# A change to a kernel

A Trainium2 kernel in raw Bass. Each change is traced through the code before it is run; then its result is given, and at the end why.

## The inputs

From the reference program:

~~~python
kernel_name = 'mk_gnn_preln_d2_gnn_r8_1e8d78'
~~~

The reference program's inputs, by name, type and shape:

~~~text
x: float32 [3750, 256]
src: int32 [120000]
dst: int32 [120000]
edge_type_8: int32 [120000]
L0_gnn_conv_weights: float32 [8, 4, 256, 64]
L0_gnn_attn_l: float32 [8, 4, 64]
L0_gnn_attn_r: float32 [8, 4, 64]
L0_gnn_h_bias: float32 [256]
L1_gnn_basis: float32 [4, 256, 256]
L1_gnn_comp: float32 [8, 4]
L1_gnn_loop_w: float32 [256, 256]
L1_gnn_h_bias: float32 [256]
L1_gnn_ln_gamma: float32 [256]
L1_gnn_ln_beta: float32 [256]
~~~

## The kernel

This version passes the check below. Parts that the changes do not touch are left out, as marked.

~~~python
from contextlib import ExitStack
import concourse.bass as bass
import numpy as np
from concourse import mybir
N, E, D, NREL, NH, HD = 3750, 120000, 256, 8, 4, 64
NB = 30
TAIL = N - (NB - 1) * 128
PAIRS = (E + NB * 255) // 256
CH = 2 * PAIRS
G = 32
KT = -(-CH // 128)
PAD = KT * 128 - CH
GROUPS = [(PAD, G - PAD)] + [(k, G) for k in range(G, KT * 128, G)]
SLOTS = E // 128 + NB
TWOS = (SLOTS - NB) // 2 * 2
END1 = G + TWOS
GROUPS1 = [(k, min(G, END1 - k)) for k in range(0, END1, G)]
UNITS = [(k, 1) for k in range(G - (SLOTS - TWOS), G)] + [(k, 2) for k in range(G, END1, 2)]
ENT = 2 * NB + 3
ENDS = [(3 * i, 3 * i + 3, 3 * i + 4, 3 * i + 5, 3 * i + 6) for i in range(8)] + [
    (24, 26, 27, 28, 29), (26, 27, 29, 29, None), (27, NB, 30, None, None)]
ER, EC = 125, 960
PARTS = (slice(0, 112), slice(112, ER))
EP = E + 128
ROW0 = D + NH
WIDE = NREL * (ROW0 + NH)
CW = 424
FAR = 1048576.0
NEG = -1e30
CUT = 1e31
BIG = float(2.0**100)
F32, I32, BF16, FR = mybir.dt.float32, mybir.dt.int32, mybir.dt.bfloat16, mybir.dt.float32r
UPPER = -4096
ND = 5
CUTS = 15
SIGNS = 21
TURN = 23
ALU = mybir.AluOpType
ACT = mybir.ActivationFunctionType
AX = mybir.AxisListType.X
VE, SE, SYE = mybir.EngineType.DVE, mybir.EngineType.Activation, mybir.EngineType.SP
def program(nc, x, src, dst, et, w0, al, ar, hb0, basis, comp, loopw, hb1, gam, bet, out):
    tab0 = nc.dram_tensor("tab0", [NB * 128 * NREL, ROW0], F32).ap()
    tab1 = nc.dram_tensor("tab1", [NB * 128 * NREL, D], F32).ap()
    w1d = nc.dram_tensor("w1d", [128, 2, 2048], F32).ap()
    xn = nc.dram_tensor("xn", [NB, 128, D], F32).ap()
    tab1p = tab1.rearrange("(q r) f -> q (r f)", r=NREL)
    sdst = nc.dram_tensor("sdst", [EP, 1], F32).ap()
    skey = nc.dram_tensor("skey", [EP, 1], F32).ap()
    okey = nc.dram_tensor("okey", [E], F32).ap()
    place = nc.dram_tensor("place", [N, 1], F32).ap()
    dlt = nc.dram_tensor("dlt", [KT * 128, 128], BF16).ap()
    typ = nc.dram_tensor("typ", [KT * 128, 128], BF16).ap()
    qd = nc.dram_tensor("qd", [KT * 128, 127], F32).ap()
    maskd = nc.dram_tensor("maskd", [6, KT, 4, 4, G], F32).ap()
    rtot = nc.dram_tensor("rtot", [ER], F32).ap()
    ctx = ExitStack()
    with ctx:
        def sb(name, shape, dt=F32):
            return ctx.enter_context(nc.sbuf_tensor(name, shape, dt))
        def sem(name):
            return ctx.enter_context(nc.semaphore(name))
        def over(name, shape, dt, at):
            return nc.alloc_sbuf_tensor_at(name, shape, dt, offset=at)[tuple(slice(None) for _ in shape)]
        X = sb("X", [128, NB, D])
        acc_at = nc.sbuf_base
        x_at = acc_at - 4 * NB * D
        ACC = sb("ACC", [128, NB * ROW0])
        z_at = nc.sbuf_base
        Z = sb("Z", [128, 2 * G * ROW0])
        FE = Z.rearrange("p (s k f) -> p s k f", s=2, f=ROW0)
        STF = Z[:, 0:2 * NREL * ROW0].rearrange("p (s n) -> p s n", s=2)
        ST = Z[:, 0:2 * NREL * ROW0].rearrange("p (s r f) -> p s r f", s=2, f=ROW0)
        z0 = 2 * NREL * ROW0
        W0 = Z[:, z0:z0 + 4096].rearrange("p (c n) -> p c n", c=2)
        BAS = Z[:, z0 + 4096:z0 + 6144].rearrange("p (c b o) -> p c b o", c=2, b=4)
        PRD = Z[:, z0 + 6144:z0 + 8192]
        oh_at = nc.sbuf_base
        OHZ = sb("OHZ", [128, 2 * G * 128])
        OH = OHZ.rearrange("p (s k d) -> p s k d", s=2, d=128)
        ERB = ACC[:, 6656:6656 + NB * 32]
        DLB = OHZ[:, G * 128:].bitcast(BF16).rearrange("p (s k e) -> p s k e", s=2, e=128)
        ALR = (OHZ[:, 4800:6848], Z[:, z0 + 4096:z0 + 6144])
        DN, SN, TN, KN, JN = (OHZ[0:ER, EC * i:EC * (i + 1)] for i in range(5))
        TK = OHZ[:, 4800:5824].rearrange("p (t e) -> p t e", e=128)
        TL = OHZ[:, 5824:6848].rearrange("p (t e) -> p t e", e=128)
        H = OHZ[:, 6848:7360].rearrange("p (s f) -> p s f", s=2)
        MR = OHZ[0:48, 7360:7872].rearrange("p (g h k) -> p g h k", g=4, h=4)
# ... lines 89 to 91 left out
        DL = sb("DL", [128, KT * 128], BF16)
        KI = sb("KI", [128, KT * 128], I32)
        td_at = nc.sbuf_base
        TD = sb("TD", [128, KT, 128])
        TY = TD[:, :, :].rearrange("p t e -> p (t e)").bitcast(BF16).rearrange("p (s c) -> p s c", s=2)
        iob = sb("iob", [128, 128])
        IDX = sb("IDX", [128, 130])
        before, ident, after = IDX[:, 0:128], IDX[:, 1:129], IDX[:, 2:130]
# ... lines 100 to 107 left out
        WH = over("wh0", [128, 2, WIDE], FR, acc_at)
        WX = over("wx0", [128, 2, WIDE], FR, z_at + 4 * z0 + 32768)
        HX = over("hx0", [128, 2, 2, 256], FR, acc_at + 8 * WIDE)
        W1 = over("w1", [128, 2, 2048], F32, x_at)
        ST1 = over("st1", [128, 4, 512], F32, x_at + 16384)
        XB = over("xb", [128, 2, D], F32, x_at + 24576)
        HT = over("ht", [128, 2, 128], F32, x_at + 26624)
        LWS = over("lws", [128, 2, D], F32, x_at + 27648)
        HB0 = over("hb0s", [128, D], F32, x_at + 29696)
        HB1 = over("hb1s", [1, D], F32, wex_at)
        HXA = over("hxa", [128, 2, ND, 256], FR, dl_at)
        ELB = sb("ELB", [128, ND, 32])
        MT = ACC[:, 5632:7680]
# ... lines 121 to 152 left out
        ERM = sb("ERM", [128, 1024])
        TLB = ERM[:, 0:512].bitcast(BF16).rearrange("p (t e) -> p t e", e=128)
        TYB = ERM[:, 512:1024].bitcast(BF16).rearrange("p (t e) -> p t e", e=128)
        ERG = sb("ERG", [128, G // 2, 96], BF16)
        TI = OHZ[:, 1920:2944].bitcast(I32).rearrange("p (t e) -> p t e", e=128)
# ... lines 158 to 164 left out
        TDF = TD[:, :, :].rearrange("p t e -> p (t e)")
# ... lines 166 to 169 left out
        EV = sb("EV", [128, G * 4])
        E2 = sb("E2", [128, G * 4])
        QQ = sb("QQ", [128, 129])
        FW = sb("FW", [128, 128])
        BW = sb("BW", [128, 128])
        MX = sb("MX", [128, 128])
        ZR = sb("ZR", [128, 128])
        EX = sb("EX", [128, 128])
        PK = sb("PK", [128, 2])
        RV = sb("RV", [1, 2, 128])
        MK = sb("MK", [1, 6, 128])
        MA = sb("MA", [128, 6, KT])
        MB = sb("MB", [128, 4, KT])
        MC = sb("MC", [128, 2, KT])
        sf = sb("sf", [1, 128])
        tb = sb("tb", [1, 128])
        CF = sb("CF", [1, 2, 128])
        CC = sb("CC", [128, 2])
# ... lines 188 to 199 left out
        PB = [ctx.enter_context(nc.psum_tensor(f"PB{i}", [128, 512], F32)) for i in range(8)]
# ... lines 201 to 203 left out
        def sort_if_needed(e):
# ... lines 205 to 207 left out
            def hold(s, to):
                e.wait_ge(s, to)
                e.sem_inc(q_1, 1)
            def chain(s, base):
                done = [0]
                def link(ins):
                    ins.then_inc(s, 1)
                    done[0] += 1
                    hold(s, base + done[0])
                return link, done
            def total(link, to):
                w = 64
                while w:
                    link(e.tensor_tensor(tree[:, 0:w], tree[:, 0:w], tree[:, w:2 * w], ALU.add))
                    w //= 2
                link(e.tensor_copy(to, tree[:, 0:1]))
            def piece(i, second):
                link, done = chain(q_c[second], i * (28 if second else 26))
                e.dma_start(di, dst[bass.ds(i * ER, ER)].rearrange("(p o) -> p o", o=1)).then_inc(q_l[second], 16)
                e.dma_start(dr, dst[bass.ds(i * ER, ER)].rearrange("(o q) -> o q", o=1).to_broadcast([ER, ER]))\
# ... lines 228 to 254 left out
                hold(q_s[second], (i + 1) * 16)
                assert done[0] == (28 if second else 26), done
            with e.If(e.value_load(flag[0:1, 0:1], min_val=0, max_val=E) > 0):
                link, done = chain(q_a, 0)
                link(e.memset(drf, -1.0))
                link(e.memset(lower, 1.0))
# ... lines 261 to 293 left out
        s_key, s_pad, s_minus, s_cn, s_cs, s_flag = (sem(f"s_{n}") for n in ("key", "pad", "minus", "cn", "cs", "flag"))
        s_off, s_bkc, s_bt, s_blk, s_loc, s_pt, s_kt = (sem(f"s_{n}") for n in ("off", "bkc", "bt", "blk", "loc", "pt", "kt"))
        s_m, s_w1p, s_er, s_dp, s_nx, s_mt, s_mr = (sem(f"s_{n}") for n in ("m", "w1p", "er", "dp", "nx", "mt", "mr"))
        s_sc, s_ty, s_es, s_oh, s_pick, s_eg = (sem(f"s_{n}") for n in ("sc", "ty", "es", "oh", "pick", "eg"))
        s_e2, s_et, s_pk, s_row, s_cf, s_cc = (sem(f"s_{n}") for n in ("e2", "et", "pk", "row", "cf", "cc"))
        s_z, s_fx, s_mx, s_zr, s_xr, s_wt, s_fm1, s_ff, s_ef = (
            sem(f"s_{n}") for n in ("z", "fx", "mx", "zr", "xr", "wt", "fm1", "ff", "ef"))
        s_sr, s_pair, s_add, s_acc, s_o1, s_ge, s_pl = (
            sem(f"s_{n}") for n in ("sr", "pair", "add", "acc", "o1", "ge", "pl"))
        s_sg = sem("s_sg")
        o_dve, o_act, o_pool = (sem(f"o_{n}") for n in ("dve", "act", "pool"))
# ... lines 305 to 328 left out
        NG = len(GROUPS)
        full = (NB - 1) * 128
        XS = ((0, 2), (2, 6), (6, 14), (14, 22), (22, NB - 1))
        NORMS = [(0, 2), (2, 6)] + [(a, a + 3) for a in range(6, NB, 3)]
        NPAIR = CH // 2
        NUNIT = len(UNITS)
        FIN = 11
        def x_of(k):
            return next((i for i, (a, b) in enumerate(XS) if k < b), len(XS))
        def norm_of(b):
            return next(i for i, (a, c) in enumerate(NORMS) if b < c) + 1
        def hx_of(b, i):
            return HXA[:, i, b, :] if b < ND else HX[:, i, b % 2, :]
        def product_no(b, j):
            if b < ND:
                return 4 * b + j + 1 if j < 4 else 4 * ND + b + 1
            return 5 * b + j + 1
        def reuses_hx(b):
            return b >= ND + 2
        def pair_no(g, q):
            return (GROUPS[g][0] - PAD) // 2 + q
        def units_before(k):
            return sum(a < k for a, n in UNITS)
        def units_of(g):
            k0, n = GROUPS1[g]
            return range(units_before(k0), units_before(k0 + n))
        def quarters(g):
            return -(-GROUPS[g][1] // 8)
        def batch_no(g, c):
            return sum(quarters(i) for i in range(g)) + c // 8
        def halves(g):
            return 2 if GROUPS[g][1] > 4 else 1
        def scored(g, half):
            return sum(halves(i) for i in range(g)) + half + 1
        def all_scored(g):
            return scored(g, halves(g) - 1)
        def mask_loads(g):
            return 1 if GROUPS[g][1] == G else 4
        def added_in_turn(g):
            return 0 if GROUPS[g][1] <= 8 else 9 if g == NG - 1 else 4
        def cuts(g):
            return (6, 10, 14) if g == NG - 1 else (5, 8, 11)
        def landed(layer, g, k):
            if layer == 0:
                return d_fe[g % 2][0], sum(16 * GROUPS[i][1] for i in range(g % 2, g + 1, 2))
            before = sum(16 * GROUPS[i][1] for i in range(g % 2, NG, 2)) if k == 0 else 0
            return d_fe[g % 2][k], before + sum(16 * (part(i, c) == k) for i in range(g % 2, g + 1, 2) for c in range(GROUPS1[i][1])
                                               if not absent(GROUPS1[i][0] + c))
        def part(g, c):
            return c // 4 if g == len(GROUPS1) - 1 else c // 8
        def absent(k):
            return k < UNITS[0][0]
        def rows0(g):
            return FE[:, g % 2, 0:GROUPS[g][1], :]
        def rows1(g, k):
            return FE[:, g % 2, k, 0:D]
        def added_by(g):
            return NPAIR + units_before(GROUPS1[g][0] + GROUPS1[g][1])
        def finished_in(g):
            return g - 4
        def product_of(r, j):
            return 5 * NB + 5 * r + j + 1
        def moved(r, j):
            return 3 * NB + 4 * r + j + 1
        def quarter_bank(j):
            return PB[2 + j % 2]
        def block_rows(e, engine, r, t):
            if r == NB - 1:
                return t[full:full + min(128, t.shape[0] - full)]
            at = nc.values_load_multi_w_load_instructions(
                nbi[0:1, r:r + 1], engines=[engine], min_val=0, max_val=(NB - 2) * 128, skip_runtime_bounds_check_because=
                "the table of ranks holds the numbers of blocks 0 to NB - 2, times 128")[1]
            return t[bass.ds(at[0], 128)]
        class Order:
            def __init__(self, own):
                self.own, self.count, self.past = own, {}, []
            def of(self, s=None):
                s = s or self.own
                self.count[s.num] = n = self.count.get(s.num, 0) + 1
                self.past = [(s, n), *self.past[:1]]
                return s, 1
            def last(self, k=1):
                return self.past[k - 1]
        def head_rows(n):
            return (lambda t: t.rearrange("p (h k) -> p h k", h=4),
                    lambda t: t.rearrange("p (h k) -> p h k", h=4)[:, :, 0],
                    lambda t: t.rearrange("p (h k) -> p h k", h=4)[:, :, n - 1])
        cgv, g0, m0, fz, fe, fm = (g4[:, i, :] for i in range(6))
        rings = (6, 7, 1, 0), (6, 7, 1, 2, 3)
        def bank(p):
            return PB[rings[0][p % 4] if p < NPAIR else rings[1][(p - NPAIR) % 5]]
        def features(t, j):
            return t[:, 2 * ROW0 * j:2 * ROW0 * (j + 1)].rearrange("p (r f) -> p r f", f=ROW0)[:, :, 0:D]
        def two(t):
            return t.rearrange("p (r f) -> p r f", f=D)
        def heads(t):
            return t[:, :, 0:NREL * ROW0].rearrange("p c (r f) -> p c r f", f=ROW0)[:, :, :, D:ROW0]
        def stores(b):
            return 16 * (b // 2)
        def by_chunk(t):
            return t.rearrange("(t p) -> p t", p=128)
        ctx.enter_context(nc.allow_non_contiguous_dma(reason="columns of at most 125 words"))
        block = ctx.enter_context(nc.Block())
        @block.sync
        def _(sp):
            def load_x(i):
                a, b = XS[i]
                sp.dma_start(X[:, a:b, :], x[a * 128:b * 128, :].rearrange("(b p) f -> p b f", p=128)).then_inc(d_x[i], 16)
            load_x(0)
            for j in range(4):
                n = slice(512 * j, 512 * j + 512)
                sp.dma_start(W0[:, :, n], w0.rearrange("(c p) n -> p c n", p=128)[:, :, n]).then_inc(d_w[j], 16)
            load_x(1)
            for a, t in enumerate((al, ar)):
                sp.dma_start(ALR[a], t.rearrange("(o r) h d -> o (r h d)", o=1).to_broadcast([128, 2048])).then_inc(d_a[a], 16)
# ... lines 444 to 508 left out
            def load_targets(g):
                k0, n = GROUPS[g]
                sp.dma_start(DLB[:, g % 2, 0:n, :].rearrange("p k e -> p (k e)"),
                             dlt[k0:k0 + n, :].rearrange("(o k) e -> o (k e)", o=1).to_broadcast([128, n * 128])
                             ).then_inc(d_dlb[g % 2], 16)
            def load_types(g):
                k0, n = GROUPS[g]
                a = -(-n // 8)
                sp.dma_start(TY[0:32 * a, g % 2, 0:128 * n // a],
                             typ[k0:k0 + n, :].rearrange("(a k) e -> a (k e)", a=a).unsqueeze(1).to_broadcast([a, 32, 128 * n // a])
                             ).then_inc(d_ty[g % 2], 16)
            def load_masks(g):
                k0, n = GROUPS[g]
                w = 4 // mask_loads(g)
                for h in range(0, 4, w):
                    sp.dma_start(MK[:, :, n * h:n * h + n * w],
                                 maskd[:, k0 // 128, k0 % 128 // G, h:h + w, k0 % G:k0 % G + n].rearrange("(o i) h k -> o i (h k)", o=1)).then_inc(d_gm, 16)
            def load_steps(g):
                k0, n = GROUPS[g]
                sp.dma_start(QQ[0:4 * n, 1:128],
                             qd[k0:k0 + n, :].unsqueeze(0).to_broadcast([4, n, 127])).then_inc(d_gq, 16)
# ... lines 530 to 540 left out
            def load_block(r):
                if r > 1:
                    sp.wait_ge(s_h, NB + r - 1)
                    sp.wait_ge(d_xn[r % 2], 16 * (r // 2))
                t = block_rows(sp, SYE, r, x)
                sp.dma_start(XB[0:t.shape[0], r % 2, :], t).then_inc(d_xb[r % 2], 16)
            def store_block(r):
                sp.wait_ge(s_xn, r + 1)
                sp.dma_start(xn[r], XB[:, r % 2, :]).then_inc(d_xn[r % 2], 16)
            def store_table(r):
                t = block_rows(sp, SYE, r, tab1p)
                for j in range(4):
                    sp.wait_ge(s_ev, moved(r, j))
                    sp.dma_start(t[:, 512 * j:512 * j + 512], ST1[:, j, :]).then_inc(d_st[j], 16)
# ... lines 555 to 568 left out
            for g in range(NG):
# ... lines 570 to 579 left out
                r = finished_in(g)
                if 0 <= r and g < NG - 1:
                    store_block(r)
                    if r:
# ... lines 584 to 610 left out
        def _(pool):
# ... lines 612 to 653 left out
            def relation_weights(c, relations):
                for r in relations:
                    w = (PRD, W0[:, 0, :])[c][:, 256 * r:256 * r + 256]
                    pool.tensor_scalar(w, BAS[:, c, 0, :], cmp_[:, 4 * r:4 * r + 1], None, ALU.mult).then_inc(*o.of())
                    for b in range(1, 4):
                        pool.wait_ge(*o.last())
                        pool.tensor_scalar(MT[:, 512:768], BAS[:, c, b, :], cmp_[:, 4 * r + b:4 * r + b + 1],
                                           None, ALU.mult).then_inc(*o.of())
                        pool.wait_ge(*o.last())
                        pool.tensor_tensor(w, w, MT[:, 512:768], ALU.add).then_inc(
                            *o.of(s_w1p if r == NREL - 1 and b == 3 else None))
            relation_weights(0, range(NREL))
            relation_weights(1, range(5))
# ... lines 667 to 676 left out
            def fetch(layer, g, tab, width):
                k0, n = (GROUPS, GROUPS1)[layer][g]
                for k in range(n):
                    if layer == 0 and g >= 2:
                        if k == 0:
                            pool.wait_ge(s_es, g)
                        elif k == 8:
                            pool.wait_ge(s_pair, min(pair_no(g - 2, 8), pair_no(g - 1, 0)))
                        elif k == 16:
                            pool.wait_ge(s_pair, pair_no(g - 1, 0))
                        elif k == 24:
                            pool.wait_ge(s_sc, scored(g, 0))
                    if layer and k % 8 == 0 and g >= 2:
                        pool.wait_ge(s_pair, NPAIR + units_before(k0 - 2 * G + k + (16 if g == len(GROUPS1) - 1 else 8)))
                    if layer and absent(k0 + k):
                        continue
                    at = bass.IndirectOffsetOnAxis(ap=KI[:, k0 + k:k0 + k + 1], axis=0)
# ... lines 694 to 696 left out
            pool.wait_ge(s_ev, 3 * NB)
            pool.wait_ge(s_kt, KT)
            pool.wait_ge(d_el, 16 * ND)
            pool.wait_ge(d_w1, 32)
# ... lines 701 to 710 left out
            pool.tensor_tensor(TD[:, :, :], TD[:, :, :], lo1[:, :].unsqueeze(2).to_broadcast([128, KT, 128]),
                               ALU.subtract).then_inc(*o.of(s_loc))
            pool.wait_ge(s_kt, KT + 4)
            pool.tensor_copy(KI[:, :], TDF).then_inc(*o.of(s_loc))
            for j in range(4):
                pool.wait_ge(d_st[j], 16 * NB)
            pool.wait_ge(s_loc, 5)
            for g in range(len(GROUPS1)):
                fetch(1, g, tab1, D)
        @block.vector
        def _(dv):
# ... lines 722 to 735 left out
            def norm_scale(a, b, no):
                dv.wait_ge(*o.last())
                dv.tensor_scalar(ve[:, a:b], mv[:, a:b, 1], 1e-5, None, ALU.add).then_inc(*o.of(s_ve))
                dv.wait_ge(s_sd, no)
                dv.reciprocal(rs[:, a:b], sd[:, a:b]).then_inc(*o.of())
                dv.wait_ge(*o.last())
                dv.scalar_tensor_tensor(nmr[:, a:b], mv[:, a:b, 0], -1.0, rs[:, a:b], ALU.mult,
                                        ALU.mult).then_inc(*o.of(s_nm))
            def first_stats(k):
                dv.wait_ge(d_x[x_of(k)], 16)
                dv.wait_ge(*o.last(2))
                dv.bn_stats(st6[:, k, :], X[:, k, :]).then_inc(*o.of())
                dv.wait_ge(*o.last())
                dv.bn_aggr(mv[:, k, :], st6[:, k, :]).then_inc(*o.of())
            def first_norm(i):
                a, b = NORMS[i]
                for k in range(a, b):
                    first_stats(k)
                norm_scale(a, b, i + 1)
            def split(raw, rest, tmp):
                dv.wait_ge(*o.last())
                dv.tensor_scalar(tmp.bitcast(I32), raw.bitcast(I32), UPPER, None, ALU.bitwise_and).then_inc(*o.of(s_wm))
                dv.wait_ge(*o.last())
                dv.tensor_tensor(rest, raw, tmp, ALU.subtract).then_inc(*o.of(s_wx))
            def flat(t):
                return t.rearrange("p c n -> p (c n)")
# ... lines 762 to 774 left out
            def fold(i):
                a, c, u = i // 4, i // 2 % 2, i % 2
                n, w = slice(1024 * u, 1024 * u + 1024), 32 * a + 16 * u
                dv.wait_ge(s_fm, i + 1)
                dv.wait_ge(*o.last(2))
                dv.tensor_reduce(wel[:, c, w:w + 16], PRD[:, n].rearrange("p (n d) -> p n d", d=HD), AX,
                                 ALU.add).then_inc(*o.of(s_fr))
            def first_columns(b):
                s = b % 2
                dv.wait_ge(s_mm, product_no(b, 0))
                if b > 1:
                    dv.wait_ge(d_tab[s], stores(b))
                dv.wait_ge(*o.last(2))
                if b >= ND:
                    dv.tensor_copy(STF[:, s, 0:CW], PB[0][:, 0:CW]).then_inc(*o.of(s_e0))
                else:
                    dv.tensor_copy(ST[:, s, 0:2, 0:D], PB[0][:, :].rearrange("p (r f) -> p r f", r=2)).then_inc(*o.of(s_e0))
            def units_first():
                def on(ins):
                    ins.then_inc(*o.of())
                    dv.wait_ge(*o.last())
                def over_chunks(t):
                    return t.unsqueeze(1).to_broadcast([128, KT, ENT])
# ... lines 798 to 807 left out
                on(dv.tensor_scalar(inc[:, :], inc[:, :], float(TWOS), None, ALU.min))
                on(dv.tensor_scalar(bse[:, :], bse[:, :], float(TWOS), None, ALU.min))
                on(dv.tensor_scalar(end61[:, twos], inc[:, :], float(G), None, ALU.add))
                on(dv.tensor_tensor(nbf[:, :], inc[:, :], bse[:, :], ALU.subtract))
# ... lines 812 to 833 left out
                on(dv.scalar_tensor_tensor(off1[:, :], kid[:, :], 128.0, off1[:, :], ALU.mult, ALU.add))
                on(dv.tensor_scalar(off1[:, :], off1[:, :], float(E), None, ALU.min))
                on(dv.tensor_copy(offi1[:, :], off1[:, :]))
                on(dv.tensor_tensor(t61, over_chunks(iob[:, 0:ENT]), of_chunk, ALU.is_equal))
# ... lines 838 to 850 left out
                def on(ins):
                    ins.then_inc(*o.of())
                    dv.wait_ge(*o.last())
                def over_ranks(t):
                    return t[:, 0:NB - 1].unsqueeze(1).to_broadcast([128, NB - 1, NB - 1])
                def down(t):
                    return t[:, 0:NB - 1].unsqueeze(2).to_broadcast([128, NB - 1, NB - 1])
# ... lines 858 to 877 left out
            def edge_counts():
# ... lines 879 to 947 left out
                def over_chunks(t):
                    return t[:, :].unsqueeze(1).to_broadcast([128, KT, NB])
# ... lines 950 to 968 left out
                dv.wait_ge(*o.last())
                dv.tensor_scalar(off[:, :], off[:, :], float(E), None, ALU.min).then_inc(*o.of())
                dv.wait_ge(*o.last())
                dv.tensor_copy(offi[:, :], off[:, :]).then_inc(*o.of(s_off))
# ... lines 973 to 976 left out
                dv.wait_ge(*o.last())
                dv.tensor_scalar(bkc[:, :], bk[:, :], float(NB - 1), None, ALU.min).then_inc(*o.of(s_bkc))
                yield
                dv.wait_ge(s_bt, 1)
# ... lines 981 to 999 left out
                for t in range(KT):
# ... lines 1001 to 1003 left out
                    dv.wait_ge(*o.last(2))
                    dv.tensor_copy(KI[:, 128 * t:128 * t + 128], PB[5][:, 384:512]).then_inc(*o.of(s_kt))
                    yield
            def masks():
# ... lines 1008 to 1044 left out
            def last_columns(b):
                s = b % 2
                dv.wait_ge(s_mm, product_no(b, 4))
                dv.wait_ge(*o.last(2))
                p, n = PB[4 + (b < ND and b % 2)], 32 if b < ND else NREL * ROW0 - 4 * CW
                dv.tensor_copy(ELB[:, b, :] if b < ND else STF[:, s, 4 * CW:NREL * ROW0], p[:, 0:n]).then_inc(*o.of())
                dv.tensor_copy(ERB[:, 32 * b:32 * b + 32], p[:, n:n + 32]).then_inc(*o.of(s_tl))
            def weights(j):
                n = slice(512 * j, 512 * j + 512)
                dv.wait_ge(d_w[j], 16)
                for c in range(2):
                    i = 2 * j + c
                    if j > 1:
                        dv.wait_ge(s_wh, i - 3)
                    split(two(W0[:, c, n]), features(WX[:, c, :], j), two(MT[:, 512 * (i % 4):512 * (i % 4) + 512]))
# ... lines 1060 to 1067 left out
            for b in range(NB):
# ... lines 1069 to 1088 left out
                if b == 3:
                    first_norm(2)
                elif b > 3 and b + 5 < NB:
                    first_stats(b + 5)
                if b > 3 and b % 3 == 0 and b + 3 < NB:
                    norm_scale(b + 3, b + 6, 3 + (b - 3) // 3)
                if b >= ND - 1:
# ... lines 1096 to 1107 left out
            dv.wait_ge(s_w1p, 2)
            dv.wait_ge(*o.last())
            dv.memset(ACC[:, :], 0.0).then_inc(*o.of(s_acc))
            places = {}
            def load_places(g):
                k0, n = GROUPS[g]
                at = nc.values_load_multi_w_load_instructions(
                    b260[k0 // 128:k0 // 128 + 1, k0 % 128 // 2:(k0 % 128 + n) // 2], engines=[VE],
                    min_val=0, max_val=(NB - 1) * ROW0, skip_runtime_bounds_check_because=
                    "the number of the block is clamped to NB - 1 on the chip")[1]
                for i, v in enumerate(at):
                    places[pair_no(g, i)] = v
            def load_units(units):
                k0, n = UNITS[units[0]]
                a = k0 % 128 // 2 if n == 2 else 64 + k0
                at = nc.values_load_multi_w_load_instructions(
                    unit_at[k0 // 128:k0 // 128 + 1, a:a + len(units)], engines=[VE],
                    min_val=0, max_val=(NB - 1) * ROW0, skip_runtime_bounds_check_because=
                    "the number of the block comes from a table of 0 to NB - 1 on the chip")[1]
                for u, v in zip(units, at):
                    places[u] = v
            def add(i, width, done):
                a = ACC[:, bass.ds(places[i], width)]
                previous = o.last()
                dv.wait_ge(s_pair, done + i + 1)
                dv.tensor_tensor(a, a, bank(done + i)[:, 0:width], ALU.add).wait_op(*previous, "sem-ge").then_inc(*o.of(s_add))
            def types(g):
                n = GROUPS[g][1]
                rows_, w = 32 * -(-n // 8), 64 * min(n, 8)
                dv.wait_ge(d_ty[g % 2], 16 * (g // 2 + 1))
                for i in range(0, 128 * min(n, 8), 512):
                    dv.wait_ge(s_sc, scored(g, i // 512))
                    dv.scalar_tensor_tensor(ERM[0:rows_, i:i + min(512, 2 * w - i)], TY[0:rows_, g % 2, i:i + min(512, 2 * w - i)], own[0:rows_, 1:2],
                                            PB[2 + i // 512][0:rows_, 0:min(512, 2 * w - i)], ALU.is_equal, ALU.mult).then_inc(*o.of(s_ty))
            def onehot0(g, c):
                k0, n = GROUPS[g]
                w = min(8, n - c)
                if g:
                    dv.wait_ge(s_pair, min(pair_no(g - 1, c // 2 + 4), pair_no(g, 0)))
                dv.tensor_tensor(OH[:, 0, c:c + w, :], DL[:, k0 + c:k0 + c + w].unsqueeze(2).to_broadcast([128, w, 128]),
                                 (iob[:, :] if c and g == NG - 1 else lanes).unsqueeze(1).to_broadcast([128, w, 128]), ALU.is_equal).then_inc(*o.of(s_oh))
            def scale_rows(g, c):
                s, n = g % 2, GROUPS[g][1]
                w = min(8, n - c)
                f = rows0(g)[:, c:c + w, 0:D].rearrange("p k (h d) -> p k h d", h=4)
                weights = PB[5][:, 256:256 + 4 * n].rearrange("p (h k) -> p k h", h=4)[:, c:c + w, :]
                dv.wait_ge(*o.last(2))
                dv.tensor_tensor(f, f, weights.unsqueeze(3).to_broadcast([128, w, 4, HD]),
                                 ALU.mult).then_inc(*o.of(s_sr))
            def attend(g):
# ... lines 1158 to 1189 left out
                L, B = RV[:, 0, 0:R], RV[:, 1, 0:R]
# ... lines 1191 to 1237 left out
            def rescale(g):
                at = places[pair_no(g, 0)]
                a = ACC[:, bass.ds(at, D)].rearrange("p (h d) -> p h d", h=4)
                den = ACC[:, bass.ds(dv.snap(at + D, min_val=D, max_val=(NB - 1) * ROW0 + D), 4)]
                dv.wait_ge(*o.last())
                dv.tensor_tensor(a, a, F4[:, :].unsqueeze(2).to_broadcast([128, 4, HD]), ALU.mult).then_inc(*o.of())
                dv.wait_ge(*o.last(2))
                dv.tensor_tensor(den, den, F4[:, :], ALU.mult).then_inc(*o.of())
# ... lines 1246 to 1275 left out
            for g in range(NG):
# ... lines 1277 to 1282 left out
                cut = cuts(g)
                for q in range(begun, min(cut[0], before)):
                    add(q0 - before + q, ROW0, 0)
                next(steps)
                for q in range(cut[0], min(cut[1], before)):
                    add(q0 - before + q, ROW0, 0)
                if g == NG - 1:
                    onehot0(g, 8)
                next(steps)
                for q in range(cut[1], min(cut[2], before)):
                    add(q0 - before + q, ROW0, 0)
                if g == NG - 1:
# ... lines 1295 to 1321 left out
            def onehot(g):
                k0, n = GROUPS1[g]
                if g >= 2:
                    dv.wait_ge(s_pair, NPAIR + units_before(k0 - G))
                dv.tensor_tensor(OH[:, g % 2, 0:n, :], DL[:, k0:k0 + n].unsqueeze(2).to_broadcast([128, n, 128]),
                                 lanes.unsqueeze(1).to_broadcast([128, n, 128]), ALU.is_equal).then_inc(*o.of(s_o1))
            dv.wait_ge(d_rows, 2 * 16)
            dv.wait_ge(s_ev, 7 * NB)
            dv.wait_ge(*o.last())
            dv.wait_ge(s_kt, KT + 4)
            dv.tensor_copy(lanes, iob[:, :]).then_inc(*o.of())
            dv.tensor_copy(shift, rows[:, 3, :]).then_inc(*o.of())
# ... lines 1334 to 1337 left out
            def stats(a, b):
                for r in range(a, b):
                    dv.wait_ge(s_ge, r + 1)
                    dv.wait_ge(*o.last())
                    dv.bn_stats(st6[:, r, :], ACC[:, ROW0 * r:ROW0 * r + D]).then_inc(*o.of())
                    dv.wait_ge(*o.last())
                    dv.bn_aggr(mv[:, r, :], st6[:, r, :]).then_inc(*o.of())
                dv.wait_ge(*o.last())
                dv.tensor_scalar(ve[:, a:b], mv[:, a:b, 1], 1e-5, None, ALU.add).then_inc(*o.of(s_ve))
            def scaled(a, b, no):
                dv.wait_ge(s_sd, no)
                dv.wait_ge(*o.last())
                dv.reciprocal(rs[:, a:b], sd[:, a:b]).then_inc(*o.of())
                for r in range(a, b):
                    t = ACC[:, ROW0 * r:ROW0 * r + D]
                    dv.wait_ge(*o.last())
                    dv.scalar_tensor_tensor(t, t, mv[:, r, 0:1], gamma, ALU.subtract, ALU.mult).then_inc(*o.of())
                    dv.wait_ge(*o.last())
                    dv.scalar_tensor_tensor(X[:, r, :], t, rs[:, r:r + 1], X[:, r, :], ALU.mult, ALU.add).then_inc(*o.of(s_pl))
            dv.wait_ge(s_own, NB)
            for g in range(len(GROUPS1)):
                units = units_of(g)
                for i in range(0, len(units), 16):
                    load_units(units[i:i + 16])
                    for u in units[i:i + 16]:
                        add(u, D, NPAIR)
                if g < NB:
                    if g == 0:
                        dv.wait_ge(d_back, 6 * 16)
                    dv.tensor_tensor(X[:, g, :], X[:, g, :], shift, ALU.add).then_inc(*o.of())
                if g + 2 < len(GROUPS1):
                    onehot(g + 2)
                for i, (a, b, ready, at, then) in enumerate(ENDS):
# ... lines 1371 to 1380 left out
        def _(ac):
            o = Order(o_act)
            def root(a, b, no):
                ac.wait_ge(s_ve, no)
                ac.activation(sd[:, a:b], ve[:, a:b], ACT.Sqrt).then_inc(*o.of(s_sd))
            def relu(b):
                ac.wait_ge(s_nm, norm_of(b))
                if b > 1:
                    ac.wait_ge(s_tr, b - 1)
                ac.activation(H[:, b % 2, :], X[:, b, :], ACT.Relu, bias=nmr[:, b:b + 1],
                              scale=rs[:, b:b + 1]).then_inc(*o.of(s_h))
            def upper(b):
                ac.wait_ge(s_hm, b + 1)
                if reuses_hx(b):
                    ac.wait_ge(s_mm, product_no(b - 2, 4))
                ac.activation(hx_of(b, 0), H0[:, b % 2, :], ACT.Copy).then_inc(*o.of(s_hi))
            def columns(b, j):
                s = b % 2
                ac.wait_ge(s_mm, product_no(b, j))
                if b > 1:
                    ac.wait_ge(d_tab[s], stores(b))
                if b >= ND:
                    ac.activation(STF[:, s, CW * j:CW * j + CW], PB[j][:, 0:CW], ACT.Copy).then_inc(*o.of(s_ev))
                else:
                    ac.activation(ST[:, s, 2 * j:2 * j + 2, 0:D], PB[j][:, :].rearrange("p (r f) -> p r f", r=2),
                                  ACT.Copy).then_inc(*o.of(s_ev))
# ... lines 1407 to 1417 left out
            for b in range(NB):
                columns(b, 1)
                if b and b + 1 < NB:
                    upper(b + 1)
                columns(b, 2)
# ... lines 1423 to 1439 left out
                if b + 2 < NB:
                    relu(b + 2)
                if b >= 3 and b % 3 == 0 and b + 3 < NB:
                    root(b + 3, b + 6, 3 + (b - 3) // 3)
            def turned(g):
                d = DLB[:, g % 2, 0:GROUPS[g][1], :].rearrange("p k e -> p (k e)")
                ac.wait_ge(d_dlb[g % 2], 16 * (g // 2 + 1))
                ac.activation(d, d, ACT.Abs, bias=kid[:, 0:1], scale=-1.0).then_inc(*o.of())
                ac.wait_ge(*o.last())
                ac.activation(d, d, ACT.Relu, bias=ones[:, 0:1], scale=-1.0).then_inc(*o.of())
            def stage(g):
                k0, n = GROUPS[g]
                at = nc.values_load_multi_w_load_instructions(
                    b32[k0 // 128:k0 // 128 + 1, k0 % 128 // 2:(k0 % 128 + n) // 2], engines=[SE],
                    min_val=0, max_val=(NB - 1) * 32, skip_runtime_bounds_check_because=
                    "the number of the block is clamped to NB - 1 on the chip")[1]
                if g:
                    ac.wait_ge(s_sc, all_scored(g - 1))
                for q in range(n // 2):
                    ac.activation(ERG[:, q, :].rearrange("p (i r) -> p i r", i=3), ER3[:, :, bass.ds(at[q], 32)],
                                  ACT.Copy).then_inc(*o.of(s_eg if q == n // 2 - 1 else None))
            def move_quarter(r, j):
                ac.wait_ge(s_mm, product_of(r, j))
                if r:
                    ac.wait_ge(d_st[j], 16 * r)
                ac.activation(ST1[:, j, :], quarter_bank(j)[:, :], ACT.Copy).then_inc(*o.of(s_ev))
            def move_own(r):
                ac.wait_ge(s_mm, product_of(r, 4))
                ac.activation(ACC[:, ROW0 * r:ROW0 * r + D], PB[2][:, 0:D], ACT.Copy).then_inc(*o.of(s_own))
            def normed(r):
                root(r, r + 1, FIN + r)
                ac.wait_ge(s_nm, FIN + r)
                if r:
                    ac.wait_ge(s_tr, NB + r)
                ac.activation(H0[:, 1, :], XB[:, r % 2, :], ACT.Relu, bias=nmr[:, r:r + 1], scale=rs[:, r:r + 1]).then_inc(*o.of(s_h))
            def move_flipped(r):
                ac.wait_ge(s_tr, NB + r + 1)
                ac.activation(HT[:, :, :].rearrange("p c n -> p (c n)"), PB[3][:, 0:256], ACT.Copy).then_inc(*o.of(s_ht))
# ... lines 1478 to 1487 left out
            for g in range(NG):
                k0, n = GROUPS[g]
                R = 4 * n
# ... lines 1491 to 1515 left out
            for i in range(2):
                ac.wait_ge(s_pt, KT + i + 1)
                ac.activation(DL[:, 512 * i:512 * i + 512], PB[2 + i][:, :], ACT.Copy).then_inc(*o.of(s_kt))
            for i in range(2):
                ac.wait_ge(s_pt, KT + i + 3)
                ac.activation(TDF[:, 512 * i:512 * i + 512], PB[4 + i][:, :], ACT.Copy).then_inc(*o.of(s_kt))
            for r in range(last, NB):
                move_flipped(r)
# ... lines 1524 to 1531 left out
            for i, (first, end, ready, at, then) in enumerate(ENDS):
                ac.wait_ge(s_add, added_by(ready))
                for r in range(first, end):
                    t = ACC[:, ROW0 * r:ROW0 * r + D]
# ... lines 1536 to 1538 left out
        def _(pe):
            def flip(b):
                pe.wait_ge(s_h, b + 1)
                if b > 1:
                    pe.wait_ge(s_lo, b - 1)
                to = PB[6 + b % 2]
                pe.transpose(to[:, 0:128], H[:, b % 2, 0:128], ident[:, :])
                pe.transpose(to[:, 128:256], H[:, b % 2, 128:256], ident[:, :]).then_inc(s_tr, 1)
            def product(upper, lower, to, parts):
                for i, hx in enumerate((upper, lower)):
                    for c in range(2):
                        for u in range(2 - i):
                            last = pe.matmul(to, hx[:, 128 * c:128 * c + 128], parts[u](c),
                                             start=(i == 0 and c == 0 and u == 0), stop=(i == 1 and c == 1))
                last.then_inc(s_mm, 1)
            def columns(b, j):
                if b == 0:
                    pe.wait_ge(s_wh, 2 * j + 2)
                    pe.wait_ge(s_wx, 2 * j + 2)
                if b == ND and j == 0:
                    pe.wait_ge(s_wh, 11)
                    pe.wait_ge(s_wx, 11)
                if j == 0:
                    pe.wait_ge(s_hi, b + 1)
                    pe.wait_ge(s_lo, b + 1)
                if b and j == 0:
                    pe.wait_ge(s_e0, b)
                elif j == 4:
                    pe.wait_ge(s_tl, b)
                elif b:
                    pe.wait_ge(s_ev, 3 * (b - 1) + j)
                if b < ND:
                    n, parts = 512, [lambda c, w=w: features(w[:, c, :], j) for w in (WH, WX)]
                else:
                    n = min(CW, WIDE - CW * j)
                    parts = [lambda c, w=w: w[:, c, CW * j:CW * j + n] for w in (WH, WX)]
                product(hx_of(b, 0), hx_of(b, 1), PB[j][:, 0:n], parts)
            def rest(b):
                if b == 0:
                    pe.wait_ge(s_wh, 9)
                    pe.wait_ge(s_wx, 9)
                else:
                    pe.wait_ge(s_tl, b - 1)
                product(hx_of(b, 0), hx_of(b, 1), PB[4 + b % 2][:, 0:64], [lambda c, w=w: w[:, c, :] for w in (weh, wex)])
            pair = 0
            def weigh(g, k, n, width, slot):
                nonlocal pair
                if 4 <= pair < NPAIR:
                    pe.wait_ge(s_add, pair - 3)
                if pair >= NPAIR + 5:
                    pe.wait_ge(s_add, pair - 4)
                p = bank(pair)[:, 0:width]
                for i in range(n):
                    rows_ = rows1(g, k + i) if width == D else rows0(g)[:, k + i, :]
                    last = pe.matmul(p, OH[:, slot, k + i, :], rows_, start=(i == 0), stop=(i == n - 1))
                last.then_inc(s_pair, 1)
                pair += 1
            pe.wait_ge(s_const, 1)
            flip(0)
            for b in range(NB):
                columns(b, 0)
                columns(b, 1)
                if b + 1 < NB:
                    flip(b + 1)
                columns(b, 2)
                columns(b, 3)
                if b >= ND:
                    columns(b, 4)
                elif b == ND - 1:
                    for k in range(ND):
                        rest(k)
                if b == CUTS:
                    pe.wait_ge(s_cn, 1)
                    pe.wait_ge(s_sg, 1)
                    pe.matmul(PB[5][:, 256:288], ones[0:ER, :], cnp[0:ER, 0:32], start=True, stop=True).then_inc(s_cs, 1)
# ... lines 1614 to 1620 left out
                for t in () if b < TURN else (b - TURN,) if b + 1 < NB else range(b - TURN, KT):
                    pe.wait_ge(s_loc, 1)
                    pe.wait_ge(d_off, 16 * 2 * KT)
                    if t:
                        pe.wait_ge(s_kt, t)
                    else:
                        pe.wait_ge(s_blk, 1)
# ... lines 1628 to 1652 left out
            def select(g):
                n = GROUPS[g][1]
                parts = -(-n // 8)
                pe.wait_ge(s_ty, all_scored(g))
                if g == 0:
                    pe.wait_ge(s_pick, 1)
                for j in range(min(n, 8)):
                    to = PB[4][:, 128:256].rearrange("p (a k h) -> p a k h", a=4, h=4)[:, 0:parts, j, :]
                    last = pe.matmul(to, ERM[0:32 * parts, 128 * j:128 * j + 128],
                                     pick[0:32 * parts, 0:4 * parts].rearrange("p (a h) -> p a h", h=4), start=True, stop=True)
                last.then_inc(s_es, 1)
            def late(g, a, b):
                for q in range(a, min(b, GROUPS[g][1] // 2)) if g >= 0 else ():
                    if q % 4 == 0:
                        pe.wait_ge(s_oh if q else s_sr, batch_no(g, 2 * q) + 1)
                        if q and g == NG - 1:
                            pe.wait_ge(s_sr, batch_no(g, 2 * q) + 1)
                    weigh(g, 2 * q, 2, ROW0, 0)
            def flip_block(r):
                pe.wait_ge(s_h, NB + r + 1)
                if r:
                    pe.wait_ge(s_ev, moved(r - 1, 3))
                if r == finished_in(NG - 1):
                    pe.wait_ge(s_kt, KT + 2)
                pe.transpose(PB[3][:, 0:128], H0[:, 1, 0:128], ident[:, :])
                pe.transpose(PB[3][:, 128:256], H0[:, 1, 128:256], ident[:, :]).then_inc(s_tr, 1)
# ... lines 1679 to 1714 left out
            for g in range(NG):
                k0, n = GROUPS[g]
                R = 4 * n
# ... lines 1718 to 1736 left out
                late(g, 0, 3)
                if g + 1 < NG and halves(g + 1) > 1:
                    scores(g + 1, 1)
                late(g, 3, 4)
                if g + 1 < NG:
                    select(g + 1)
                r = finished_in(g)
                if r > 0:
                    block_products(r - 1)
                if r >= 0 and g + 1 < NG:
                    flip_block(r)
            late(NG - 1, 4, 16)
            last = finished_in(NG - 1)
            pe.wait_ge(s_loc, 4)
            pe.wait_ge(s_own, last)
            pe.wait_ge(s_ev, moved(last - 1, 3))
            for i in range(4):
                for t in range(4):
                    tile = TD[:, 4 * i + t, :] if i < 2 else ERM[:, 512 * (i - 2) + 128 * t:512 * (i - 2) + 128 * t + 128]
                    last = pe.transpose(PB[2 + i][:, 128 * t:128 * t + 128], tile, ident[:, :])
                last.then_inc(s_pt, 1)
            for r in range(finished_in(NG - 1), NB):
                flip_block(r)
                block_products(r)
            pe.wait_ge(s_add, NPAIR)
            pe.wait_ge(s_own, NB)
            pe.wait_ge(s_ev, moved(NB - 1, 3))
            for g in range(len(GROUPS1)):
                pe.wait_ge(s_o1, g + 1)
                for u in units_of(g):
                    k, n = UNITS[u]
                    if u == units_of(g)[0] or part(g, k % G) != part(g, k % G - 1):
                        pe.wait_ge(*landed(1, g, part(g, k % G)))
                    weigh(g, k % G, n, D, g % 2)
_INS = ['x', 'src', 'dst', 'edge_type_8', 'L0_gnn_conv_weights', 'L0_gnn_attn_l', 'L0_gnn_attn_r', 'L0_gnn_h_bias',
        'L1_gnn_basis', 'L1_gnn_comp', 'L1_gnn_loop_w', 'L1_gnn_h_bias', 'L1_gnn_ln_gamma', 'L1_gnn_ln_beta']
def kernel(**inputs):
    import concourse.bacc as _bacc
    from concourse.bass_utils import run_bass_kernel_spmd as _run
    nc = _bacc.Bacc("TRN2", target_bir_lowering=False, num_devices=1)
    arrays, args = {}, []
    for name in _INS:
        a = np.asarray(inputs[name])
        if name == 'L0_gnn_conv_weights':
            a = a.transpose(2, 0, 1, 3).reshape(D, NREL * D)
        a = np.ascontiguousarray(a)
        arrays[f"in_{name}"] = a
        args.append(nc.dram_tensor(f"in_{name}", a.shape, mybir.dt.from_np(a.dtype), kind="ExternalInput").ap())
    o = nc.dram_tensor("out_0", (N, D), F32, kind="ExternalOutput").ap()
    program(nc, *args, o)
    r = _run(nc, [arrays], core_ids=[0])
    return r.results[0]["out_0"]
~~~

## The check

Each version is built for the chip and then run in the instruction-level simulator with its race detector on. The run must end, and the outputs must be finite and agree with the reference within bounds. A version can fail by a data race, a semaphore race, a deadlock, NaN or inf, wrong values, a read of memory that it has not written, or a refusal by the build. The simulator fills memory that was never written with NaN and refuses most reads of bytes that still belong to an earlier tile.

## Change 1, to the kernel above

~~~diff
--- before.py
+++ after.py
@@ -414,9 +414,14 @@
                     lambda t: t.rearrange("p (h k) -> p h k", h=4)[:, :, 0],
                     lambda t: t.rearrange("p (h k) -> p h k", h=4)[:, :, n - 1])
         cgv, g0, m0, fz, fe, fm = (g4[:, i, :] for i in range(6))
-        rings = (6, 7, 1, 0), (6, 7, 1, 2, 3)
+        ring0, ring1 = (6, 7, 1, 0), (6, 7, 1, 2, 3, 4)
         def bank(p):
-            return PB[rings[0][p % 4] if p < NPAIR else rings[1][(p - NPAIR) % 5]]
+            if p < NPAIR:
+                return PB[ring0[p % 4]]
+            u = p - NPAIR
+            return PB[ring1[u // 2 % len(ring1)]][:, 256 * (u % 2):256 * (u % 2) + 256]
+        def bank_full(p):
+            return p + 1 if p < NPAIR else NPAIR + min((p - NPAIR) // 2 * 2 + 2, NUNIT)
         def features(t, j):
             return t[:, 2 * ROW0 * j:2 * ROW0 * (j + 1)].rearrange("p (r f) -> p r f", f=ROW0)[:, :, 0:D]
         def two(t):
@@ -1129,7 +1134,7 @@
             def add(i, width, done):
                 a = ACC[:, bass.ds(places[i], width)]
                 previous = o.last()
-                dv.wait_ge(s_pair, done + i + 1)
+                dv.wait_ge(s_pair, bank_full(done + i))
                 dv.tensor_tensor(a, a, bank(done + i)[:, 0:width], ALU.add).wait_op(*previous, "sem-ge").then_inc(*o.of(s_add))
             def types(g):
                 n = GROUPS[g][1]
@@ -1585,8 +1590,8 @@
                 nonlocal pair
                 if 4 <= pair < NPAIR:
                     pe.wait_ge(s_add, pair - 3)
-                if pair >= NPAIR + 5:
-                    pe.wait_ge(s_add, pair - 4)
+                if pair >= NPAIR + 2 * len(ring1) and (pair - NPAIR) % 2 == 0:
+                    pe.wait_ge(s_add, pair - 2 * len(ring1) + 2)
                 p = bank(pair)[:, 0:width]
                 for i in range(n):
                     rows_ = rows1(g, k + i) if width == D else rows0(g)[:, k + i, :]
@@ -1761,6 +1766,7 @@
             pe.wait_ge(s_add, NPAIR)
             pe.wait_ge(s_own, NB)
             pe.wait_ge(s_ev, moved(NB - 1, 3))
+            pe.wait_ge(s_kt, KT + 4)
             for g in range(len(GROUPS1)):
                 pe.wait_ge(s_o1, g + 1)
                 for u in units_of(g):
~~~

### Trace

1. The hunks, in order.
 - `rings` becomes `ring0` (6, 7, 1, 0) and `ring1` (6, 7, 1, 2, 3, 4). `bank(p)` for layer 1 now returns one 256-column half of a bank, two consecutive units per bank. `bank_full(p)` is new.
 - `add` waits `s_pair` for `bank_full(done + i)`.
 - `weigh` waits `s_add` only on even units, from unit 12 on, for `pair - 10`.
 - The tensor engine waits `s_kt` for `KT + 4` before layer 1.

2. Constants. PAIRS = (120000 + 7650)//256 = 498, so CH = 996, NPAIR = 498 and KT = 8. SLOTS = 937 + 30 = 967 and TWOS = 936. There are 31 single units (k = 1..31), and END1 = 968. The double units start at k = 32..966, 468 of them, so NUNIT = 499. GROUPS1 has 31 groups, the last with 8 chunks. Group 0 holds units 0..30, group 1 holds 31..46, group 2 holds 47..62, and group 30 holds 495..498.

3. Shapes. In layer 0 `bank(p)[:, 0:width]` still takes 260 columns of a whole tensor. In layer 1 the width is D = 256. Unit 0 gets PB[6] columns 0:256, unit 1 gets 256:512, unit 2 gets PB[7] 0:256, unit 11 gets PB[4] 256:512, and unit 12 gets PB[6] 0:256. A half is 1024 bytes, so no matmul crosses a 2 KiB bank. Slicing an already sliced view is what `rows0(g)[:, k + i, :]` does as well. The vector add takes one PSUM operand and one SBUF operand, as before.

4. Does the `start=True` of the second unit spoil the first unit's sum? The Trainium skill's PSUM page says `first_mm` clears the written bits of the whole bank on the touched quadrants, but not the data. Unit 32 (two chunks) writes its half with start, then accumulates with stop. Only afterwards does unit 33 clear the bits and write the other half. Matmuls complete in program order, and no matmul returns to unit 32's half before the bank is recycled. Within unit 33 the first matmul sets its own columns' bits and the second adds. The two groups are never open together, so both sums survive.

5. Can a vector read meet a tensor engine write in the same bank? For unit 0, `bank_full` is 498 + min(2, 499) = 500, and `s_pair` reaches 500 only once units 0 and 1 are done. Unit 1 gives 500 too. Units 30 and 31 give 530. Unit 498 gives 498 + min(500, 499) = 997, the exact final count of `s_pair`, so the last half-filled bank does not wait for a missing unit. In layer 0 the value is p + 1, identical to before. The read side is closed.

6. Recycling. Unit 12 is pair 510. The condition `pair >= NPAIR + 12` holds and it is even, so the wait is `s_add >= 500`. Adds 0..499 include units 0 and 1, both tenants of PB[6]. Unit 13 has no wait, but PB[6] was already drained for unit 12, and add 12 cannot read before unit 13 finishes. In the middle, unit 46 (pair 544) waits 534, so units up to 35 are added; its bank is ring position 23 % 6 = 5, last held by units 34 and 35. The last, unit 498 (pair 996), waits 986, covering units 486 and 487, and 498//2 - 6 = 243 = 486//2. Only `add` increments `s_add` in the printed lines, and each add also waits for the previous one. The counts are exact.

7. Group boundaries are the suspicious place. Group 0 has an odd number of units, so each group's last unit shares a bank with the next group's first: 30 with 31, 46 with 47, 494 with 495. Does add 30 wait for something that the vector engine issues only later? Unit 31 needs `s_o1 >= 2`. The loop issues `onehot(g + 2)` after the adds of g, so masks for groups 0 and 1 must come before the loop; that call lies in lines 1334 to 1337, left out. The passing PE cannot begin group 0 without onehot 0, and the loop never makes onehot 1, so both must be made ahead of the loop. Whether both precede the loop follows because the loop has no other call for group 1.
 For add 46 (g = 1), unit 47 needs `s_o1 >= 3`, which is onehot(2), issued at the end of trip g = 0. For add 494 (g = 29), unit 495 needs onehot(30), issued in trip 28. One group of lead is enough.

8. The rows of the next group. Unit 31 needs `landed(1, 1, 0)`. Fetch of group 1 has no `s_pair` wait. Unit 47 needs group 2 part 0, whose fetch waits `NPAIR + units_before(8)`, that is 7 units of group 0. Unit 495 needs group 30's first chunks, whose fetch waits `units_before(912)`, in group 28. None waits for an add of the current group. Units 31, 47, ..., 495 are odd, so `weigh` asks no `s_add` there either.

9. Can tensor and vector engines block each other elsewhere? Even unit u needs adds through u - 11, which is odd; that add needs `s_pair` through u - 11 only, already behind. `onehot(g + 2)` needs group g's units, which its adds already waited for. The gates in ENDS use `added_by(ready)`, the count through a group's last unit; that add now also needs the first unit of the next group, which step 7 shows free to run. For ready = 30 it is 997, the total. No cycle appears.

10. PB[4] is new in the ring; its first write is unit 10. Earlier the transposes i = 2 wrote PB[4], and ACT copies it out in `TDF[...] ... PB[4 + i]` with `s_kt`. `s_kt` gets 8 from the vector engine and 4 from ACT, total 12 = KT + 4, so the new wait requires every increment and cannot be met by a subset. It is reachable: ACT performs those copies before `move_flipped`, and the transposes they need were issued earlier on the same tensor queue. Are there other users of PB[4]? The printed block paths use PB[2] and PB[3], by `quarter_bank`, `move_own` and `move_flipped`. The body of `block_products` is left out, but its products are drained by `s_own` NB and `s_ev` moved(29, 3).

11. Other ring banks. PB[6], PB[7] and PB[1] are freed by `s_add >= NPAIR`; PB[2] and PB[3] by the `s_own` and `s_ev` waits, with `s_kt` also covering the transposes in them. The waits of `fetch` and `onehot` on `s_pair` count units, and neither the number nor the order of units changes. Whether an omitted line still names `rings` cannot be seen; all printed uses are replaced.

12. Weighing. The riskiest accesses are the cross-group shared bank and the first write of PB[4]. The first is closed by `bank_full` together with `onehot(g + 2)` running one group ahead, the second by `pe.wait_ge(s_kt, KT + 4)`. Accumulation, recycling counts and the odd final unit all close. The forecast is that the version passes.

Verdict before the run: it passes the check (chance of passing: 91 in 100).

### Result

The version passed the check.

## Why change 1 passed

A near version failed with a data race:

~~~text
PsumBankConflict: PSUM bank conflict (core 0): DVE READ(PB6) and the earlier PE WRITE(PB6) both use PSUM bank 6, partitions 0-31, and nothing orders them: the earlier instruction is PE instruction #4425 and engine DVE is only synchronized with PE instructions through #4419.
Prior Instruction I-32748 :  PE Matmult out=[dt.float32@PB6_set+256:[[512, 128], [1, 256]]] in=[dt.float32@Z_set+1820:[[16640, 128], [1, 256]], dt.float32@OHZ_set+896:[[8192, 128], [1, 128]]] start_tensor_calc=True stop_tensor_calc=True tile_size=(128, 128) tile_position=(0, 0)  update:S[s_pair]++1
[cut]
~~~

From that version to this one:

~~~diff
--- before.py
+++ after.py
@@ -419,6 +419,8 @@
             if p < NPAIR:
                 return PB[ring0[p % 4]]
-            i = (p - NPAIR) % (2 * len(ring1))
-            return PB[ring1[i % len(ring1)]][:, 256 * (i // len(ring1)):256 * (i // len(ring1)) + 256]
+            u = p - NPAIR
+            return PB[ring1[u // 2 % len(ring1)]][:, 256 * (u % 2):256 * (u % 2) + 256]
+        def bank_full(p):
+            return p + 1 if p < NPAIR else NPAIR + min((p - NPAIR) // 2 * 2 + 2, NUNIT)
         def features(t, j):
             return t[:, 2 * ROW0 * j:2 * ROW0 * (j + 1)].rearrange("p (r f) -> p r f", f=ROW0)[:, :, 0:D]
@@ -1133,5 +1135,5 @@
                 a = ACC[:, bass.ds(places[i], width)]
                 previous = o.last()
-                dv.wait_ge(s_pair, done + i + 1)
+                dv.wait_ge(s_pair, bank_full(done + i))
                 dv.tensor_tensor(a, a, bank(done + i)[:, 0:width], ALU.add).wait_op(*previous, "sem-ge").then_inc(*o.of(s_add))
             def types(g):
@@ -1589,6 +1591,6 @@
                 if 4 <= pair < NPAIR:
                     pe.wait_ge(s_add, pair - 3)
-                if pair >= NPAIR + 2 * len(ring1):
-                    pe.wait_ge(s_add, pair - 2 * len(ring1) + 1)
+                if pair >= NPAIR + 2 * len(ring1) and (pair - NPAIR) % 2 == 0:
+                    pe.wait_ge(s_add, pair - 2 * len(ring1) + 2)
                 p = bank(pair)[:, 0:width]
                 for i in range(n):
~~~

Two 256-column units now share each layer 1 bank. The danger is that the vector engine reads one half while the tensor engine writes the other, since the checker and the Trainium skill's PSUM page both count a conflict by bank and quadrant, not by column.

`bank` puts units 2m and 2m+1 together. `bank_full` delays both adds until both are written: units 0 and 1 each wait for 500, and the lone unit 498 waits for 997. The recycling wait sits on the even unit: pair 510 waits `s_add` 500, so both old tenants are drained before either half is rewritten.

The near version placed units u and u+6 in one bank, and `add` waited only for its own unit. Its message shows a PE write at `PB6_set+256` from `OHZ_set+896` and `Z_set+1820`, that is chunk 7 (7·128, 7·260), which is unit 6. PE #4425 is six instructions after #4419, the last one DVE is synchronized with, which fits the read of unit 0 in the other half. Its `s_add` wait, `pair - 2 * len(ring1) + 1`, began at unit 12 and so never held back unit 6. All three differing places are needed for the cure: pairing, the full-bank wait and the even-unit recycling.

On a chip. No chip run of this version is shown, and a pass in the simulator leaves that open.

The trace in hindsight. The forecast was right. Steps 5 and 6 decided it; step 7 showed that the shared bank at a group boundary cannot deadlock. The recounts agree: NUNIT 499, waits 500, 530 and 997, recycling 500, 534 and 986. Step 7 inferred the early masks from lines left out, and step 10 leaned on the unprinted `block_products`. Step 10 also passed over `select`, which writes `PB[4][:, 128:256]` in layer 0; its reader is not printed, so that hand-over to the new ring bank was left open. The pass settles these doubts, and the one about a leftover use of `rings` in step 11, for the checker.

To carry over. When two accumulation results are packed into column halves of one PSUM bank, check that the reader of either half waits until both are written, or that the write of the other half waits for that read, and that the first rewrite waits until both are read. Check too that the partner's production never depends on the delayed reader, above all across group boundaries and for an odd last unit.
